# A change to a kernel

A Trainium2 kernel in raw Bass. Each change is traced through the code before it is run; then its result is given, and at the end why.

## The inputs

From the reference program:

~~~python
kernel_name = 'mk_adaln_attn_ffn_d2_seqx_r8_929da6'
~~~

The reference program's inputs, by name, type and shape:

~~~text
x: float32 [4, 256, 256]
fside_BxSxS_0: float32 [4, 256, 256]
cond_512: float32 [4, 64]
L0_cond_w: float32 [256]
L0_cond_u: float32 [256]
L0_attn_w_qkv: float32 [256, 768]
L0_attn_w_o: float32 [256, 256]
L0_attn_dw1: float32 [256, 1, 4, 128]
L0_attn_qkw: float32 [1, 4, 128, 4, 16]
L0_attn_dd_w: float32 [256, 1, 64]
L0_cond2_w: float32 [256]
L0_cond2_u: float32 [256]
L0_ffn_router_w: float32 [16, 256]
L0_ffn_w_gate: float32 [16, 256, 176]
L0_ffn_w_up: float32 [16, 256, 176]
L0_ffn_w_down: float32 [16, 176, 256]
L0_ffn_sh_gate: float32 [256, 704]
L0_ffn_sh_up: float32 [256, 704]
L0_ffn_sh_down: float32 [704, 256]
L0_ffn_sh_gate_w: float32 [256, 1]
L1_cond_w: float32 [256]
L1_cond_u: float32 [256]
L1_attn_wq: float32 [256, 256]
L1_attn_wk: float32 [256, 64]
L1_attn_wv: float32 [256, 64]
L1_attn_wo: float32 [256, 256]
L1_cond2_w: float32 [256]
L1_cond2_u: float32 [256]
L1_ffn_W1: float32 [8, 256, 512]
L1_ffn_b1: float32 [8, 512]
L1_ffn_W2: float32 [8, 512, 512]
L1_ffn_b2: float32 [8, 512]
L1_ffn_W3: float32 [8, 512, 256]
L1_ffn_b3: float32 [8, 256]
L1_ffn_Wg: float32 [256, 8]
L1_ffn_bg: float32 [8]
~~~

## The kernel

This version passes the check below. Parts that the changes do not touch are left out, as marked.

~~~python
from contextlib import ExitStack
import concourse.bass as bass
from concourse import mybir
import numpy as np
F32 = mybir.dt.float32
BF16 = mybir.dt.bfloat16
F16 = mybir.dt.float16
U32 = mybir.dt.uint32
ALU = mybir.AluOpType
ACT = mybir.ActivationFunctionType
X = mybir.AxisListType.X
P = 128
B, T, C = 4, 256, 256
NT = B * T
CT = C // P
TT = T // P
BANK = 512
N0, HD0 = 16, 16
# ... lines 19 to 33 left out
UNITS = (NT * 2 + E1 * (P - 1)) // P
PAIRS = (UNITS - E1) // 2
SINGLES = UNITS - 2 * PAIRS
TILES = PAIRS + SINGLES
SIZES = [2, 1] * 2 + [2, 1, 1] + [2, 1] * 2 + [2, 1, 1] + [2, 1]
assert SIZES.count(2) == PAIRS and SIZES.count(1) == SINGLES
UNIT0 = [sum(SIZES[:j]) for j in range(TILES + 1)]
TABLE_AT = [SIZES[:j].count(2) if n == 2 else PAIRS + SIZES[:j].count(1) for j, n in enumerate(SIZES)]
SLOTS = 2 * P
MADE = Y0N
ROW = C + 5
W1WORDS = CT * 512 + 4 * 512 + 4 * C
PIECES = 2 * E1
CHUNKS = W1WORDS // 2 // 512
CHUNKS_AT = ((0,), (1, 2), (3,), (4, 5), (6,), (7,))
TAU = NT // P
FIRST_LATE = 2 * B + 1
LATE = 4 * B - FIRST_LATE
# ... lines 52 to 59 stand in the diff
    def __init__(self, eng, own):
        self.eng, self.own, self.n = eng, own, 0
        self.last = None
    def __call__(self, ins):
        ins.then_inc(self.own, 1)
        self.n += 1
        self.last = (self.own, self.n)
    def tell(self, ins, sem, value):
        ins.then_inc(sem, 1)
        self.last = (sem, value)
    def settle(self):
        self.eng.wait_ge(*self.last)
def spread(ap, axis, n):
    shape = list(ap.shape)
    return ap.unsqueeze(axis).broadcast_to(shape[:axis] + [n] + shape[axis:])
def build(nc, d, out, slots0, made0, slots, split1, made1):
    ctx = ExitStack()
    with ctx:
# ... lines 78 to 90 left out
        ident = sb("ident", P)
# ... lines 92 to 101 left out
        at = [0]
# ... lines 103 to 115 left out
        at[0] = 0
        wqkv, dw1, qkw, ddw, wo0 = cut(CT, 3 * C), cut(CT, 512), cut(4, 64), cut(CT, 64), cut(CT, C)
        qk, v0 = cut(TT, 2, C), cut(TT, C)
        dd, mixw, sq, ms = cut(TT, 64), cut(TT, 4, 4, N0), cut(TT * 4, 2, N0), cut(TT * 4, 2)
# ... lines 120 to 126 left out
        qT, kTb = qkT[:, 0:CT], qkT[:, CT:]
        qwT, kwT = cut(2 * CT, T), cut(2 * CT, T)
        rankq, rankkT = cut(2, 384), cut(2, 384)
        diag_pre, diag_post = cut(4, TT * 2, P), cut(4, TT * 2, P)
# ... lines 131 to 136 left out
        at[0] = 0
# ... lines 138 to 149 left out
        table0_end, at[0] = at[0], table0_at
        mid0, midT0 = cut(2, I0), cut(2, 2, P)
        at[0] = max(at[0], table0_end)
        rows0_at = at[0]
        rows0 = cut(2, TAU, ROW0)
        rows0_end, at[0] = at[0], rows0_at
        x0, XT0, y0, act0 = cut(X0N, ROW0), cut(2, CT, P), cut(Y0N, C), cut(2, I0)
        at[0] = max(at[0], rows0_end)
# ... lines 158 to 160 left out
        tiles0_end, at[0] = at[0], wt0_at + 3 * W0WORDS
        shgu, shact = cut(CT, 2 * SH0), cut(2, 512)
        at[0] = max(at[0], tiles0_end)
        sum0_at = consts_at - TAU * C - TAU
        assert at[0] <= sum0_at
        at[0] = sum0_at
# ... lines 167 to 170 left out
        at[0] = consts_at
# ... lines 172 to 175 left out
        at[0] = hT_words
# ... lines 177 to 185 left out
        at[0] = 0
# ... lines 187 to 193 left out
        before, begin = cut1(2, E1 + 1), cut1(2, E1 + 1)
# ... lines 195 to 198 left out
        at[0] = hT_words
# ... lines 200 to 210 left out
        ps = ctx.enter_context(nc.psum_tensor("ps", [P, 8, BANK], F32))
        ld = {n: sem(f"loaded_{n}") for n in ("cond", "first", "x", "attn0", "moe0", "shared", "attn1", "moe1")}
        dve_own, act_own, pool_own = sem("dve_own"), sem("act_own"), sem("pool_own")
# ... lines 214 to 217 left out
        projected, evac_a, evac_d = sem("projected"), sem("evacuated_act"), sem("evacuated_dve")
        mix_ready, norm_in, norm_out = sem("mix_ready"), sem("norm_in"), sem("norm_out")
        s_ready, s_read = sem("scores_ready"), sem("scores_read")
# ... lines 221 to 224 left out
        dg_pre, dg_post = sem("diag_pre_ready"), sem("diag_post_ready")
# ... lines 226 to 250 left out
        XT_pe, XT_ready, h_split, w_picked = sem("tile_turned"), sem("XT_ready"), sem("hidden_split"), sem("slot_weights")
        out_summed = sem("out_summed")
        l_ready, l_read = sem("hidden_ready"), sem("hidden_read")
        y1_ready, y1_read = sem("y1_ready"), sem("y1_read")
        stacked, values_ready = sem("stacks_ready"), sem("values_ready")
        sig1_ready, cond1_ready = sem("sigmoid1_ready"), sem("conditioned1_ready")
        pads_ready, qkv1_pe, stack1_ready = sem("pads_ready"), sem("qkv1_ready"), sem("stacks1_ready")
        turn1_pe, turn1_read = sem("stacks1_turned"), sem("stacks1_turned_read")
        s1_pe, max1_done = sem("scores1_ready"), sem("scores1_max_done")
        turn2_pe, turn2_read = sem("maxed_queries_turned"), sem("maxed_queries_read")
        st1_pe, exp1_done, pv1_pe = sem("scores1T_ready"), sem("probs1T_ready"), sem("pv1_done")
        oraw_read, oturn_pe, onorm_done = sem("outputs1_read"), sem("outputs1_turned"), sem("outputs1_normed")
        fin1_pe, fin1_read, wo1_pe = sem("o1_turned"), sem("o1T_ready"), sem("wo1_done")
        def stored1(j):
            first_layer = (TILES0 + MADE - 1 - j % MADE) // MADE
            return 16 * (first_layer + sum(SIZES[i] for i in range(j % MADE, j + 1, MADE)))
        block = ctx.enter_context(nc.Block())
# ... lines 268 to 275 stand in the diff
            return (6 if tau < SHD_EARLY else 0) + tau // 2
        def rows_bank(q):
            return (7, 6, 4, 5)[q]
        def shared_banks(u, up=0):
            return (6, 2, 4)[u % 3] + up
        @block.sync
        def _(sp):
            def load(dst, src, s):
                sp.dma_start(dst, src).then_inc(s, 16)
            load(condv[:], d["cond"].partition_broadcast(P), ld["cond"])
            load(wu[:], d["wu"], ld["cond"])
            load(kT[:, :, 0:T], d["fT"][:, :, 0:T], ld["first"])
            load(kT[:, :, T:], d["fT"][:, :, T:], ld["x"])
            load(xT[:], d["xT"], ld["x"])
            load(ident[:], d["ident"], ld["x"])
            for dst, n in ((wqkv, "wqkv"), (dw1, "dw1"), (qkw, "qkw"), (ddw, "ddw"), (wo0, "wo0")):
                load(dst, d[n], ld["attn0"])
# ... lines 293 to 301 left out
            for e in range(E1 + 2):
                sp.dma_start(slots[e * REGION:(e + 1) * REGION].rearrange("(a r) c -> r a c", r=P),
                             spread(d["blank"], 1, REGION // P)).then_inc(slots_blank, 16)
            for e in range(E0 + 1):
                sp.dma_start(slots0[e * REGION:(e + 1) * REGION].rearrange("(a r) c -> r a c", r=P),
                             spread(d["blank0"], 1, REGION // P)).then_inc(blank0, 16)
# ... lines 308 to 417 left out
        def _(pool):
# ... lines 419 to 434 left out
            for b in range(B):
                pool.wait_ge(norm_in, b + 1)
                pool.tensor_tensor(ms, ms, spread(small[:, 40:42], 1, TT * 4), ALU.pow).then_inc(norm_out, 1)
# ... lines 438 to 467 left out
            for stage, taus in enumerate((range(HEAD), range(HEAD, HEAD + TT), range(HEAD + TT, TAU))):
# ... lines 469 to 483 left out
        def _(act):
# ... lines 485 to 500 left out
                act.activation(sig[:], xT[:, :, bass.ds(b * T, T)], ACT.Tanh, scale=0.5).then_inc(sig_ready, 1)
            act.wait_ge(ld["x"], 48)
            def outputs_turned(b):
                act.wait_ge(tail_pe, b * TAIL0 + 8)
                act.activation(oT.rearrange("p a t -> p (a t)"), ps[:, 3], ACT.Copy).then_inc(tail_act, 1)
            sigmoid_batch(0)
            act.wait_ge(c_dve, 8)
            act.activation(ek[:, :, T:], ek[:, :, T:], ACT.Exp).then_inc(c_act, 1)
            for b in range(B):
                for h in range(2):
                    act.wait_ge(projected, b * PROJ0 + 1 + h)
                    act.activation(hid[:, 2 * h:2 * h + 2].rearrange("p c t -> p (c t)"), ps[:, 6 + h],
                                   ACT.Gelu_apprx_tanh).then_inc(evac_a, 1)
                if b:
                    outputs_turned(b - 1)
                for tt in range(TT):
                    act.wait_ge(projected, b * PROJ0 + 4 + 3 * tt)
                    act.activation(v0[:, tt], ps[:, 1 + 2 * tt, 0:C], ACT.Copy).then_inc(evac_a, 1)
# ... lines 519 to 525 stand in the diff
                act.activation(rankq[:, 1], ps[:, 3, 0:384], ACT.Copy).then_inc(evac_a, 1)
                act.wait_ge(projected, b * PROJ0 + 21)
                act.activation(rankkT[:, 1], ps[:, 5, 0:384], ACT.Copy).then_inc(evac_a, 1)
                def exps(n):
                    s = n % 2
                    act.wait_ge(lmax, b * N0 + n + 1)
                    if n >= 2:
                        act.wait_ge(r_ready, b * N0 + n - 1)
                    if n >= 3:
                        act.wait_ge(h_done, b * N0 + n - 2)
                        act.wait_ge(t_ready, b * N0 + n - 2)
                    act.activation(prob[:, n % 3, 0:P], logit[:, s, 0:P], ACT.Exp, bias=nmax[:, s, 0:1], scale=-1.0,
                                   accum_out=rsum[:, s, 0:1])
                    act.activation(prob[:, n % 3, P:], logit[:, s, P:], ACT.Exp, bias=nmax[:, s, 1:2], scale=-1.0,
                                   accum_out=rsum[:, s, 1:2]).then_inc(p_exp, 1)
                def second_rank(n):
                    if n >= 2:
                        act.wait_ge(lmax, b * N0 + n - 1)
                    for tt, cols in enumerate((slice(0, P), slice(P, 384))):
                        ins = act.activation(second[:, n % 2, cols], rankq[:, 1, cols], ACT.Copy,
                                             scale=mixw[:, tt, 0, 3, n:n + 1])
                    ins.then_inc(second_ready, 1)
                def normalise(n):
                    act.wait_ge(r_ready, b * N0 + n + 1)
                    for tt, cols in enumerate((slice(0, P), slice(P, 384))):
                        ins = act.activation(prob[:, n % 3, cols], prob[:, n % 3, cols], ACT.Copy,
                                             scale=rinv[:, n % 2, tt:tt + 1])
                    ins.then_inc(p_norm, 1)
                def turn_out(n):
                    act.wait_ge(t_ready, b * N0 + n + 1)
                    if n >= 2:
                        act.wait_ge(pv_done, b * N0 + n - 1)
                    act.activation(probT[:, n % 2], ps[:, 2 + n % 2, 0:384], ACT.Copy).then_inc(t_read, 1)
                def diagonals_post(n):
                    if n >= 4:
                        act.wait_ge(pv_done, b * N0 + n - 3)
                    for tt in range(TT):
                        for i in range(2):
                            ins = act.activation(diag_post[:, n % 4, 2 * tt + i], ident[:], ACT.Copy,
# ... lines 565 to 571 stand in the diff
                    pair = (2 * p, 2 * p + 1)
                    if p:
                        turn_out(2 * p - 2)
                        turn_out(2 * p - 1)
                        diagonals_post(2 * p - 1)
                    for n in pair:
                        if n < N0:
                            exps(n)
                    for n in pair:
                        if n + 2 < N0:
                            second_rank(n + 2)
                    for n in pair:
                        if n < N0:
                            normalise(n)
                            if n % 2 == 0:
                                diagonals_post(n)
                    if p == 1:
                        exp_slice(2 * b + 1)
# ... lines 590 to 593 left out
                for i in range(2):
                    act.wait_ge(tail_pe, b * TAIL0 + 3 + i)
# ... lines 596 to 777 left out
        def _(dve):
# ... lines 779 to 781 left out
            cs(dve.tensor_reduce(small[:, 0:4], condv[:], X, ALU.add))
# ... lines 783 to 791 left out
            cs(dve.tensor_tensor(dec[:], spread(small[:, 24:32], 2, B), spread(small[:, 8:12], 1, 4 * CT), ALU.mult))
# ... lines 793 to 798 left out
            def slice_steps(n, nth, early=False, first=False):
# ... lines 800 to 810 left out
                def forward(out, src):
                    for c in range(CT):
                        st(dve.tensor_tensor_scan(out[:, c], rate(c, T), src[:, c, cols], 0.0, ALU.mult, ALU.add))
                def backward(back, src):
                    for c in range(CT):
                        last = (b + 1) * T - 1
                        st(dve.tensor_tensor_scan(back[:, c, T - 2::-1], src[:, c, last:last + 1 - T:-1], rate(c, T - 1),
                                                  0.0, ALU.add, ALU.mult))
                    done["scan"] = st.last
                def early_own_term():
# ... lines 821 to 824 left out
                    done["own"] = st.last
                def early_sums():
                    dve.wait_ge(*done["own"])
# ... lines 828 to 880 left out
            for step in slice_steps(0, 0, first=True):
                step()
# ... lines 883 to 889 left out
            st(dve.tensor_tensor(ekv[:, :, T:], ek[:, :, T:], kT[:, :, T:], ALU.mult))
            split = []
            def residual_first(b):
                dve.wait_ge(tail_pe, b * TAIL0 + 9)
                here = xT[:, :, b * T:(b + 1) * T]
                st.tell(dve.tensor_tensor(here, here, ps[:, 7].rearrange("p (m t) -> p m t", m=CT), ALU.add),
                        x_done, b + 1)
            def condition_rows(which, cols, act_done, done):
                dve.wait_ge(route_act, act_done)
                st.tell(dve.scalar_tensor_tensor(hT[:, :, cols], hT[:, :, cols], 1.0, fac[:, which, :, cols], ALU.add, ALU.mult),
                        h_ready, done)
            own_terms = [(i, c, cols) for i, cols in ((2, slice(T, NT)), (3, slice(0, NT))) for c in range(CT)]
            def own_term_bounded(n):
                i, c, cols = own_terms[n]
                return dve.tensor_scalar(fac[:, i, c, cols], kT[:, c, cols], wu[:, 1, i, c:c + 1], 30.0, ALU.add, ALU.min)
            for b in range(B):
                def scaled_qk(tt, event):
# ... lines 907 to 937 stand in the diff
                st.settle()
                for tt in range(TT):
                    q, k = heads(qk[:, tt, 0]), heads(qk[:, tt, 1])
                    st(dve.tensor_tensor(qw[:, tt].rearrange("p i (n h) -> p i n h", h=HD0), spread(q, 1, 2),
                                         spread(mixw[:, tt, 0, 0:2], 3, HD0), ALU.mult))
# ... lines 943 to 951 stand in the diff
                    st(dve.tensor_tensor(vs[:, tt, :, 1], v, spread(dd[:, tt, 48:64], 2, HD0), ALU.mult))
                    ins = dve.tensor_tensor(vk[:, tt].rearrange("p i (n h) -> p i n h", h=HD0), spread(v, 1, 2),
                                            spread(mixw[:, tt, 3, 2:4], 3, HD0), ALU.mult)
                    if tt:
                        st.tell(ins, values_ready, b + 1)
# ... lines 957 to 969 stand in the diff
                    dve.wait_ge(s_ready, b * N0 + n + 1)
                    dve.wait_ge(second_ready, b * N0 + n + 1)
                    if n >= 2:
                        dve.wait_ge(p_exp, b * N0 + n - 1)
                    for tt in range(TT):
                        ins = dve.scalar_tensor_tensor(logit[:, s, tiles[tt]], rankq[:, 0, tiles[tt]],
                                                       mixw[:, tt, 0, 2, n:n + 1], ps[:, s, tiles[tt]],
                                                       ALU.mult, ALU.add)
                    st.tell(ins, s_read, b * N0 + n + 1)
                def maximum(n):
                    s = n % 2
                    for tt in range(TT):
                        ins = dve.tensor_tensor_reduce(logit[:, s, tiles[tt]], logit[:, s, tiles[tt]],
# ... lines 983 to 994 stand in the diff
                        dve.wait_ge(h_done, b * N0 + n)
                    for i in range(2):
                        for tt in range(TT):
                            w = mixw[:, tt, 2, i, n:n + 1]
                            dst = mixq[:, i, tiles[tt]]
                            if n == 0:
                                ins = dve.tensor_scalar(dst, prob[:, n % 3, tiles[tt]], w, None, ALU.mult)
                            else:
                                ins = dve.scalar_tensor_tensor(dst, prob[:, n % 3, tiles[tt]], w, dst, ALU.mult, ALU.add)
                    st.tell(ins, h_done, b * N0 + n + 1)
                def invert(n):
# ... lines 1006 to 1017 stand in the diff
                        if p and 2 * p + 2 < N0:
                            diagonals_pre(2 * p + 2)
                        dve.wait_ge(s_read, b * N0 + 2 * p + 1)
                        first_rank(2 * p + 1)
                        maximum(2 * p)
                        dve.wait_ge(s_read, b * N0 + 2 * p + 2)
                    if p == N0 // 2:
                        for step in own[9:12]:
                            step()
                        if b + 1 < B:
                            condition_batch(b + 1, 0, b + 2)
                    if p:
                        mix(2 * p - 2)
                    else:
                        diagonals_pre(2)
                    if p < N0 // 2:
                        maximum(2 * p + 1)
# ... lines 1035 to 1037 left out
                    else:
                        diagonals_pre(3)
                    if p < N0 // 2:
                        invert(2 * p + 1)
                    if p and 2 * p + 3 < N0:
                        diagonals_pre(2 * p + 3)
                    for step in extra.get(p, []):
                        step()
                for i in range(2):
                    dve.wait_ge(tail_pe, b * TAIL0 + 1 + i)
                    st.tell(dve.tensor_copy(mixqT[:, i], ps[:, i, 0:384]), tail_dve, b * 3 + 1 + i)
                split = slice_steps(2 * b + 2, 2 * b + 2)
                for step in split[0:4]:
                    step()
                dve.wait_ge(tail_pe, b * TAIL0 + 6)
                made = [ps[:, 4 + tt].rearrange("p (n e h) -> p e n h", e=2, h=HD0) for tt in range(TT)]
                for tt in range(TT):
                    st(dve.scalar_tensor_tensor(heads(o_tok[:, tt]), spread(dd[:, tt, 32:48], 2, HD0), 1.0,
                                                made[tt][:, 0], ALU.add, ALU.mult))
                for i in range(2):
                    for tt in range(TT):
                        st(dve.tensor_tensor(heads(o_tmp[:, tt]), heads(ps[:, tt, i * C:(i + 1) * C]),
                                             spread(mixw[:, tt, 2, 2 + i], 2, HD0), ALU.mult))
# ... lines 1061 to 1067 left out
                dve.wait_ge(tail_pe, b * TAIL0 + 7)
# ... lines 1069 to 1076 left out
                for step in split[4:6]:
                    step()
            own_term_bounded(0)
            own_term_bounded(1)
            residual_first(B - 1)
            own_term_bounded(2)
            def below_maximum(lg, pr, mx, told):
                n = pr.shape[2]
                st(dve.tensor_reduce(mx, lg[:, :, 0:n], X, ALU.max))
                st.settle()
                st.tell(dve.tensor_tensor(pr, lg[:, :, 0:n], spread(mx, 2, n), ALU.subtract), route_dve, told)
            def shares(pr, mx, act_done):
                dve.wait_ge(route_act, act_done)
                st(dve.tensor_reduce(mx, pr, X, ALU.add))
# ... lines 1091 to 1093 left out
                st(dve.tensor_tensor(pr, pr, spread(mx, 2, pr.shape[2]), ALU.mult))
# ... lines 1095 to 1118 left out
            st(dve.tensor_reduce(mx0, top0[:, :, 0:K0], X, ALU.add))
# ... lines 1120 to 1124 left out
            st(dve.tensor_tensor(top0, top0, spread(mx0, 2, 8), ALU.mult))
# ... lines 1126 to 1129 left out
            for k in range(K0):
                st(dve.tensor_tensor(oh0[:, k], spread(iota[:], 1, TAU), spread(idf0[:, :, k], 2, E0), ALU.is_equal))
            st.settle()
            st(dve.tensor_reduce(sel0.rearrange("p a e -> p (a e)"), oh0.rearrange("p k a e -> p (a e) k"), X, ALU.add))
# ... lines 1134 to 1140 left out
            st(dve.tensor_tensor(place0, ranks, spread(iota_rows0[:], 1, TAU), ALU.add))
# ... lines 1142 to 1147 left out
            st(dve.tensor_reduce(slotf0.rearrange("p k a -> p (k a)"), placed0.rearrange("p k a e -> p (k a) e"), X,
# ... lines 1149 to 1167 left out
            st(dve.tensor_tensor(passed0, spread(ends0, 1, TILES0), spread(iota_tiles0[:], 2, E0), ALU.is_le))
            st.settle()
            st(dve.tensor_reduce(tile_e0, passed0, X, ALU.add))
            st(dve.tensor_tensor(mine0, passed0, spread(ends0, 1, TILES0), ALU.mult))
            st.settle()
            st(dve.tensor_reduce(tile_at0, mine0, X, ALU.max))
# ... lines 1174 to 1184 left out
            for u in range(2, SHUNITS):
                shared_mid(u)
                if u >= 6:
                    split[u]()
# ... lines 1189 to 1205 left out
            late = [step for n in range(FIRST_LATE, 4 * B) for step in slice_steps(n, n, early=True)]
            middle(0)
            for j in range(TILES0):
# ... lines 1209 to 1212 left out
                for step in late[j * len(late) // TILES0:(j + 1) * len(late) // TILES0]:
                    step()
# ... lines 1215 to 1231 left out
            def rotate(b):
# ... lines 1233 to 1238 left out
                c, s = spread(cosk, 2, 40), spread(sink, 2, 40)
# ... lines 1240 to 1271 left out
            def maxima(i, k):
# ... lines 1273 to 1279 left out
                dve.tensor_reduce(out, ps[:, at:at + 2].rearrange("p j (r s) -> p j r s", r=nr), X, ALU.max,
                                  negate=True).then_inc(max1_done, 1)
            def normalise(i):
# ... lines 1283 to 1288 left out
                for tt in range(TT):
# ... lines 1290 to 1292 left out
                    ins = dve.tensor_tensor(dst, o, spread(scale, 3, HD1), ALU.mult)
# ... lines 1294 to 1307 left out
            def logits1(part, bank, done, told):
                dve.wait_ge(route_pe, done)
                n = part.stop - part.start
                st(dve.tensor_tensor(lg1[:, part], ps[:, bank].rearrange("p (a n) -> p a n", n=64)[:, part, 0:E1],
                                     spread(bg1, 1, n), ALU.add))
                st.settle()
                below_maximum(lg1[:, part], pr1[:, part], mx1[:, part], told)
            def choose1(part):
                n = part.stop - part.start
                choose(pr1, top1, idf1, range(part.start, part.stop))
                for k in range(2):
                    st(dve.tensor_tensor(oh1[:, k, part], spread(iota1, 1, n), spread(idf1[:, part, k], 2, E1), ALU.is_equal))
# ... lines 1320 to 1330 left out
            def combine(part, told):
                n = part.stop - part.start
                for k in range(2):
                    st(dve.tensor_tensor(placed[:, k, part], oh1[:, k, part], spread(top1[:, part, k], 2, E1), ALU.mult))
# ... lines 1335 to 1345 left out
            def place_rows(part, done, told):
# ... lines 1347 to 1349 left out
                st(dve.tensor_tensor(place[:, part], ranks, spread(iota_rows[:, 0:E1], 1, n), ALU.add))
# ... lines 1351 to 1355 left out
                for k in range(2):
                    st(dve.tensor_reduce(slotf[:, k, part], placed[:, k, part], X, ALU.add))
# ... lines 1358 to 1437 left out
            st(dve.tensor_tensor(begun, spread(count, 2, TAU), spread(full_units, 1, E1), ALU.is_ge))
            st.settle()
            st(dve.tensor_reduce(pairs_of, begun[:, :, 1::2], X, ALU.add))
            st(dve.tensor_reduce(need, begun, X, ALU.add))
# ... lines 1442 to 1456 left out
            for kind, which in kinds:
                n = which.stop - which.start
                st(dve.tensor_tensor(passed[:, which], spread(before[:, kind], 1, n), spread(iota_tiles[:, which], 2, E1 + 1),
                                     ALU.is_le))
            st.settle()
            for kind, which in kinds:
                st(dve.tensor_tensor(mine[:, which], passed[:, which], spread(begin[:, kind], 1, which.stop - which.start),
                                     ALU.mult))
            st(dve.tensor_reduce(tile_e, passed[:, :, 1:], X, ALU.add))
            st.settle()
            st(dve.tensor_reduce(tile_at, mine, X, ALU.max))
# ... lines 1468 to 1474 left out
            def pick(j):
# ... lines 1476 to 1480 left out
                st(dve.scalar_tensor_tensor(picked[:, 0:n], spread(rows[:, 0:n, C + 4], 2, 2), tile_e[:, t:t + 1],
# ... lines 1482 to 1507 left out
        def _(pe):
            def mm(o, l, r, start=True, stop=True, shared=False):
                return pe.matmul(o, l, r, start=start, stop=stop, skip_group_check=shared)
            pe.wait_ge(ld["x"], 48)
            pe.wait_ge(ld["attn0"], 128)
            def hidden0(b):
                if b == 0:
                    for k in range(CT):
# ... lines 1516 to 1519 left out
                        for c in range(4):
                            ins = mm(ps[:, 6 + c // 2, (c % 2) * T:(c % 2 + 1) * T], dw1[:, k, c * P:(c + 1) * P],
                                     xc[:, k], k + c % 2 == 0, k == CT - 1, True)
                            if k and c % 2:
                                ins.then_inc(projected, 1)
# ... lines 1525 to 1527 left out
                for c in range(4):
# ... lines 1529 to 1531 left out
                    if c % 2:
                        ins.then_inc(projected, 1)
            def tokens0(b, tt):
                tok = slice(tt * P, (tt + 1) * P)
                for o, w in ((ps[:, 2 * tt], wqkv[:, :, 0:2 * C]), (ps[:, 2 * tt + 1, 0:C], wqkv[:, :, 2 * C:]),
                             (ps[:, 2 * tt + 1, C:C + 64], ddw)):
                    for k in range(CT):
                        ins = mm(o, xc[:, k, tok], w[:, k], k == 0, k == CT - 1)
                    if w is not ddw and w.shape[2] == C:
                        continue
                    ins.then_inc(projected, 1)
            def mixing0(b):
                pe.wait_ge(evac_a, b * EVA0 + 2)
                for t2 in range(TT):
                    for c in range(4):
                        ins = mm(ps[:, 6, t2 * 256 + c * 64:t2 * 256 + (c + 1) * 64],
                                 hid[:, c, t2 * P:(t2 + 1) * P], qkw[:, c])
                ins.then_inc(projected, 1)
            for b in range(B):
                if b == 0:
                    hidden0(b)
                    tokens0(b, 0)
                mixing0(b)
                tokens0(b, 1)
                for u in range(10):
# ... lines 1557 to 1588 stand in the diff
                        pe.wait_ge(s_read, b * N0 + 2 * p)
                    for tt, cols in enumerate((slice(0, P), slice(P, 384))):
                        for n in pair:
                            rows, g = slice(32 * (n % 4), 32 * (n % 4) + 32), n // 4
                            mm(ps[:, n % 2, cols], qsT[rows, g, tt * P:(tt + 1) * P], ksT[rows, g, 0:(tt + 1) * P],
                               tt == 0, False, True)
# ... lines 1595 to 1600 stand in the diff
                        for blk, (tt, s) in enumerate(CAUSAL):
                            for i in range(2):
                                ins = mm(ps[:, n % 2, blk * P:(blk + 1) * P], rankkT[:, i, blk * P:(blk + 1) * P],
                                         diag_pre[:, n % 4, 2 * s + i], False, blk == 2 and i == 1, True)
                        ins.then_inc(s_ready, 1)
                def turn(n):
                    pe.wait_ge(p_norm, b * N0 + n + 1)
                    if n >= 2:
                        pe.wait_ge(t_read, b * N0 + n - 1)
                    for blk in range(3):
                        ins = pe.transpose(ps[:, 2 + n % 2, blk * P:(blk + 1) * P],
                                           prob[:, n % 3, blk * P:(blk + 1) * P], ident[:])
                    ins.then_inc(t_ready, 1)
                def values(p):
                    pair = (2 * p, 2 * p + 1)
                    pe.wait_ge(t_read, b * N0 + 2 * p + 2)
                    if p == 0:
                        pe.wait_ge(values_ready, b + 1)
                    vals = vs.rearrange("p t n e h -> p t n (e h)")
                    for s in range(TT):
                        for n in pair:
                            at = n // 4 % 2 * T
                            o = ps[32 * (n % 4):32 * (n % 4) + 32, 4 + n // 8, at + s * P:at + T]
                            mm(o, vals[:, s, n], probT[:, n % 2, 2 * s * P:(2 + s) * P], s == 0, s == 1, True)
                    for n in pair:
                        pe.wait_ge(dg_post, b * N0 + n + 1)
                        pT = probT[:, n % 2]
                        d0 = diag_post[:, n % 4, 0:2].rearrange("p i j -> p (i j)")
                        d1 = diag_post[:, n % 4, 2:4].rearrange("p i j -> p (i j)")
                        last = n == N0 - 1
# ... lines 1631 to 1637 stand in the diff
                    if p:
                        turn(2 * p - 2)
                        turn(2 * p - 1)
                    if p + 1 < N0 // 2:
                        scores(p + 1)
                    if p:
                        values(p - 1)
                pe.wait_ge(h_done, b * N0 + N0)
                pe.wait_ge(s_read, b * N0 + N0)
                for i in range(2):
                    for blk in range(3):
                        ins = pe.transpose(ps[:, i, blk * P:(blk + 1) * P], mixq[:, i, blk * P:(blk + 1) * P], ident[:])
                    ins.then_inc(tail_pe, 1)
                pe.wait_ge(tail_act, b * 6 + 2)
                for i in range(2):
                    for blk in range(3):
                        src = (0, 256, 512)[blk] + i * P
                        ins = pe.transpose(ps[:, 2 + i, blk * P:(blk + 1) * P], mixk[:, src:src + P], ident[:])
                    ins.then_inc(tail_pe, 1)
                pe.wait_ge(tail_act, b * 6 + 3)
                for tt in range(TT):
                    for g in range(4):
                        pe.transpose(ps[:, 4 + tt, g * P:(g + 1) * P], owT[:, g, tt * P:(tt + 1) * P], ident[:])
# ... lines 1661 to 1669 left out
                for tt in range(TT):
                    terms = [(i, s) for i in range(2) for s in range(tt + 1)]
                    for j, (i, s) in enumerate(terms):
# ... lines 1673 to 1679 left out
                for k in range(CT):
                    for tt in range(TT):
                        ins = pe.transpose(ps[:, 3, (k * TT + tt) * P:(k * TT + tt + 1) * P],
                                           o_tok[:, tt, k * P:(k + 1) * P], ident[:])
                ins.then_inc(tail_pe, 1)
                if b + 1 < B:
                    tokens0(b + 1, 0)
                    pe.wait_ge(evac_a, (b + 1) * EVA0 + 2)
# ... lines 1688 to 1702 left out
            for q in range(TAU // 2):
                for half in range(2):
                    for k in range(CT):
                        tau = 2 * q + half
                        ins = pe.transpose(ps[:, 2 + q, half * C + k * P:half * C + (k + 1) * P],
                                           hT[:, k, tau * P:(tau + 1) * P], ident[:])
# ... lines 1709 to 1742 left out
            def turn_tile0(j):
# ... lines 1744 to 1746 left out
                for k in range(CT):
                    ins = pe.transpose(ps[:, j % 2, k * P:(k + 1) * P], x0[:, j % X0N, k * P:(k + 1) * P], ident[:])
# ... lines 1749 to 1758 left out
            def turn_mid(j):
# ... lines 1760 to 1762 left out
                for k in range(2):
                    ins = pe.transpose(ps[0:HALF0, 4 + j % 2, k * P:(k + 1) * P],
                                       mid0[:, j % 2, k * HALF0:(k + 1) * HALF0], ident[:])
# ... lines 1766 to 1791 left out
            def results_turned(b):
# ... lines 1793 to 1796 left out
                for m in range(CT):
                    for half in range(TT):
                        tau = 2 * b + half
                        terms = (results0(tau % G0N)[:, 0], results0(tau % G0N)[:, 1], sum0[:, tau])
                        for n, term in enumerate(terms):
                            ins = mm(ps[:, 4 + b % 2, m * T + half * P:m * T + (half + 1) * P],
                                     term[:, m * P:(m + 1) * P], ident[:], m + half + n == 0, n == 2, True)
# ... lines 1804 to 1829 left out
            def scores(i, k):
                b, half = divmod(i, 2)
                jp, kind = divmod(k, 3)
                if i:
                    pe.wait_ge(max1_done, 6 * i + k)
                elif k >= 2:
                    pe.wait_ge(max1_done, k - 1)
                if k == 0:
                    pe.wait_ge(turn1_read, i + 1)
                    if i:
                        pe.wait_ge(turn2_read, i)
                tt, r0, nr, n = (0, 0, REP, P) if kind == 0 else (1, 2 * (kind - 1), 2, T)
                for j in range(2):
                    o = ps[:, scores_bank(i, k) + j].rearrange("p (r s) -> p r s", r=nr)[:, :, n - P:n]
                    mm(o, identb[:], spread(causal[:], 1, nr), True, False, True)
                for r in range(nr):
                    for j in range(2):
                        at32 = 32 * (2 * jp + j)
                        rows = slice(at32, at32 + 24)
                        ins = mm(ps[:, scores_bank(i, k) + j, r * n:(r + 1) * n], qT1[rows, b % 2, half, r0 + r, tt * P:(tt + 1) * P],
                                 kT1[rows, b % 2, half, 0:n], False, r == nr - 1, True)
                ins.then_inc(s1_pe, 1)
# ... lines 1852 to 1861 left out
            def scoresT(i, k):
# ... lines 1863 to 1869 left out
                for j in range(2):
                    o = ps[:, 2 + j].rearrange("p (r t) -> p r t", r=nr)[:, :, 0:P]
                    mm(o, causal[:], spread(identb[:], 1, nr), True, False, True)
# ... lines 1873 to 1895 left out
            def turn_outputs(i):
# ... lines 1897 to 1903 left out
                for tt in range(TT):
                    for r in range(REP):
                        ins = pe.transpose(ps[:, 6 + tt, r * P:(r + 1) * P],
                                           oraw[:, i % 2, r // 2, (r % 2) * T + tt * P:(r % 2) * T + (tt + 1) * P],
                                           ident[:])
                ins.then_inc(oturn_pe, 1)
            def turn_o(b):
                pe.wait_ge(onorm_done, 2 * b + 2)
                for k in range(CT):
                    for tt in range(TT):
                        ins = pe.transpose(ps[:, 6, (k * TT + tt) * P:(k * TT + tt + 1) * P],
                                           otok1[:, b % 2, tt, k * P:(k + 1) * P], ident[:])
# ... lines 1916 to 1923 left out
            def turn_rows(q):
                for half in range(2):
                    for k in range(CT):
                        tau = 2 * q + half
                        ins = pe.transpose(ps[:, rows_bank(q), half * C + k * P:half * C + (k + 1) * P],
                                           hT[:, k, tau * P:(tau + 1) * P], ident[:])
# ... lines 1930 to 1945 left out
            for k in range(6):
                scores(0, k)
            turn_maxed(0)
            for i in range(2 * B):
                b, half = divmod(i, 2)
                more = i + 1 < 2 * B
                for k in range(6):
                    scoresT(i, k)
                    if more:
                        scores(i + 1, k)
# ... lines 1956 to 1980 left out
            def turn_combination(n):
                pe.wait_ge(comb_ready, 2 * n + 1)
                for tau in range(n * HEAD, (n + 1) * HEAD):
                    ins = pe.transpose(ps[0:E1, 5 + n, tau % HEAD * P:(tau % HEAD + 1) * P], comb1[:, tau],
                                       ident[:])
                ins.then_inc(combT_pe, 1)
            def base_rows(q):
                for half in range(2):
                    tok = slice(2 * q + half, NT, TAU)
                    for k in range(CT):
                        mm(ps[:, 2 + q, half * C + k * P:half * C + (k + 1) * P], xT[:, k, tok], ident[:],
# ... lines 1992 to 2035 left out
            def layer(j, n, src, nk, c):
                slots_in = slice(0, SIZES[j] * P)
                for m in range(4):
                    if c + m >= 4:
                        pe.wait_ge(l_read, c + m - 3)
                    for k in range(nk):
                        for a, b in ((0, 0), (0, 1), (1, 0)):
                            ins = mm(ps[:, m, slots_in], weights(j, a, n, k, slice(m * P, (m + 1) * P)), src[:, b, k, slots_in],
# ... lines 2044 to 2081 left out
def kernel(**inp):
# ... lines 2083 to 2109 left out
    arrays = {
        "xT": tiles(a["x"].reshape(NT, C).T), "fT": tiles(a["fside_BxSxS_0"].reshape(NT, C).T),
        "cond": a["cond_512"], "wu": np.ascontiguousarray(np.stack([column(w), column(u)], 1)),
        "ident": np.eye(P, dtype=f4), "identb": np.eye(P).astype(ml_dtypes.bfloat16),
# ... lines 2114 to 2150 left out
~~~

## The check

Each version is built for the chip and then run in the instruction-level simulator with its race detector on. The run must end, and the outputs must be finite and agree with the reference within bounds. A version can fail by a data race, a semaphore race, a deadlock, NaN or inf, wrong values, a read of memory that it has not written, or a refusal by the build. The simulator fills memory that was never written with NaN and refuses most reads of bytes that still belong to an earlier tile.

## Change 1, to the kernel above

~~~diff
--- before.py
+++ after.py
@@ -52,8 +52,9 @@
 DONE0 = (B - 1) * T
 HEAD = TAU // 2
 EARLY = FIRST_LATE + 1
-PROJ0, EVA0, EVD0, TAIL0 = 21, 13, 10, 9
+PROJ0, EVA0, EVD0, TAIL0 = 21, 16, 7, 9
 TURNS = [(0, 0), (0, 1), (0, 4), (1, 0), (1, 1), (1, 4), (0, 2), (0, 3), (1, 2), (1, 3)]
+TURNED_ACT, TURNED_DVE = (0, 1, 2, 3, 4, 5, 6, 8), (7, 9)
 CAUSAL = [(0, 0), (1, 0), (1, 1)]
 MASKED = -1.0e30
 class Steps:
@@ -268,8 +269,10 @@
         def turned(u):
             tt, kind = TURNS[u]
             return (qsT, ksT, qwT, kwT, qkT)[kind][:, :, tt * P:(tt + 1) * P]
+        def turned_at(u):
+            return {8: 2, 9: 4}.get(u, u)
         def turned_bank(u):
-            return ps[:, u % 8].rearrange("p (g t) -> p g t", g=4)
+            return ps[:, turned_at(u)].rearrange("p (g t) -> p g t", g=4)
         def scores_bank(i, k):
             return 2 * (k % 2) if i == 0 else 0
         def shared_down_bank(tau):
@@ -519,7 +522,7 @@
                     act.activation(dd[:, tt], ps[:, 1 + 2 * tt, C:C + 64], ACT.Tanh).then_inc(evac_a, 1)
                 if b == 0:
                     sigmoid_batch(1)
-                for u in range(0, 10, 2):
+                for u in TURNED_ACT:
                     act.wait_ge(projected, b * PROJ0 + 8 + u)
                     act.activation(turned(u), turned_bank(u), ACT.Copy).then_inc(evac_a, 1)
                 act.wait_ge(projected, b * PROJ0 + 19)
@@ -565,7 +568,7 @@
                                                  scale=mixw[:, tt, 3, i, n:n + 1])
                     ins.then_inc(dg_post, 1)
                 act.wait_ge(mix_ready, b + 1)
-                act.wait_ge(evac_a, b * EVA0 + 12)
+                act.wait_ge(evac_a, b * EVA0 + 15)
                 second_rank(0)
                 second_rank(1)
                 for p in range(N0 // 2 + 1):
@@ -907,31 +910,34 @@
                     dve.wait_ge(projected, b * PROJ0 + 3 + 3 * tt)
                     st(dve.tensor_scalar(qk[:, tt, 0], ps[:, 2 * tt, 0:C], HD0 ** -0.5, None, ALU.mult))
                     st.tell(dve.tensor_copy(qk[:, tt, 1], ps[:, 2 * tt, C:]), evac_d, b * EVD0 + event)
-                scaled_qk(0, 1)
-                if b:
-                    residual_first(b - 1)
-                dve.wait_ge(projected, b * PROJ0 + 5)
-                flat = mixw.rearrange("p t c i m -> p (t c) i m")
-                st.tell(dve.tensor_copy(mixw.rearrange("p t c i m -> p (t c i m)"), ps[:, 6]), evac_d, b * EVD0 + 2)
-                st.settle()
-                st(dve.tensor_tensor(sq, flat[:, :, 0:2], flat[:, :, 0:2], ALU.mult))
-                st.settle()
-                st(dve.tensor_reduce(ms, sq, X, ALU.add))
-                st.settle()
-                st.tell(dve.tensor_scalar(ms, ms, 1.0 / N0, 1e-6, ALU.mult, ALU.add), norm_in, b + 1)
-                scaled_qk(1, 3)
-                st.settle()
-                dve.wait_ge(evac_a, b * EVA0 + 6)
                 def heads(ap):
                     return ap.rearrange("p (n h) -> p n h", h=HD0)
-                for tt in range(TT):
+                def stack_heads(tt):
                     q, k = heads(qk[:, tt, 0]), heads(qk[:, tt, 1])
+                    dve.wait_ge(evac_a, b * EVA0 + 4 + 2 * tt)
                     st(dve.scalar_tensor_tensor(qs[:, tt, :, 0], spread(dd[:, tt, 0:16], 2, HD0), 1.0, q,
                                                 ALU.add, ALU.mult))
                     st(dve.tensor_copy(qs[:, tt, :, 1], q))
                     st(dve.tensor_copy(ks[:, tt, :, 0], k))
                     st.tell(dve.tensor_tensor(ks[:, tt, :, 1], k, spread(dd[:, tt, 16:32], 2, HD0), ALU.mult),
                             stacked, b * 4 + tt + 1)
+                scaled_qk(0, 1)
+                st.settle()
+                stack_heads(0)
+                if b:
+                    residual_first(b - 1)
+                dve.wait_ge(projected, b * PROJ0 + 5)
+                flat = mixw.rearrange("p t c i m -> p (t c) i m")
+                st.tell(dve.tensor_copy(mixw.rearrange("p t c i m -> p (t c i m)"), ps[:, 6]), evac_d, b * EVD0 + 2)
+                st.settle()
+                st(dve.tensor_tensor(sq, flat[:, :, 0:2], flat[:, :, 0:2], ALU.mult))
+                st.settle()
+                st(dve.tensor_reduce(ms, sq, X, ALU.add))
+                st.settle()
+                st.tell(dve.tensor_scalar(ms, ms, 1.0 / N0, 1e-6, ALU.mult, ALU.add), norm_in, b + 1)
+                scaled_qk(1, 3)
+                st.settle()
+                stack_heads(1)
                 dve.wait_ge(norm_out, b + 1)
                 st.tell(dve.tensor_tensor(flat[:, :, 0:2], flat[:, :, 0:2], spread(ms, 3, N0), ALU.mult),
                         mix_ready, b + 1)
@@ -943,9 +949,9 @@
                     st.tell(dve.tensor_tensor(kw[:, tt].rearrange("p i (n h) -> p i n h", h=HD0), spread(k, 1, 2),
                                               spread(mixw[:, tt, 1, 0:2], 3, HD0), ALU.mult),
                             stacked, b * 4 + tt + 3)
-                for u in range(1, 10, 2):
+                for at, u in enumerate(TURNED_DVE):
                     dve.wait_ge(projected, b * PROJ0 + 8 + u)
-                    st.tell(dve.tensor_copy(turned(u), turned_bank(u)), evac_d, b * EVD0 + 4 + u // 2)
+                    st.tell(dve.tensor_copy(turned(u), turned_bank(u)), evac_d, b * EVD0 + 4 + at)
                 for tt in range(TT):
                     v = heads(v0[:, tt])
                     st(dve.tensor_copy(vs[:, tt, :, 0], v))
@@ -957,13 +963,20 @@
                     else:
                         st(ins)
                 dve.wait_ge(projected, b * PROJ0 + 18)
-                st.tell(dve.tensor_copy(rankq[:, 0], ps[:, 2, 0:384]), evac_d, b * EVD0 + 9)
-                for step in split[6:9]:
+                st.tell(dve.tensor_copy(rankq[:, 0], ps[:, 2, 0:384]), evac_d, b * EVD0 + 6)
+                def diagonals_pre(n):
+                    if n >= 4:
+                        dve.wait_ge(s_ready, b * N0 + n - 3)
+                    dve.tensor_tensor(diag_pre[:, n % 4].rearrange("p (t i) j -> p t i j", t=TT),
+                                      spread(spread(ident[:], 1, 2), 1, TT), spread(mixw[:, :, 1, 2:4, n], 3, P),
+                                      ALU.mult).then_inc(dg_pre, 1)
+                for n in range(2):
+                    diagonals_pre(n)
+                dve.wait_ge(projected, b * PROJ0 + 20)
+                st.tell(dve.tensor_copy(rankkT[:, 0], ps[:, 4, 0:384]), evac_d, b * EVD0 + 7)
+                for step in split[6:8]:
                     step()
-                dve.wait_ge(projected, b * PROJ0 + 20)
-                st.tell(dve.tensor_copy(rankkT[:, 0], ps[:, 4, 0:384]), evac_d, b * EVD0 + 10)
-                st.settle()
-                dve.wait_ge(evac_a, b * EVA0 + 12)
+                st.settle()
                 tiles = (slice(0, P), slice(P, 384))
                 def first_rank(n):
                     s = n % 2
@@ -983,12 +996,6 @@
                                                        second[:, s, tiles[tt]], -1.0, 3.0e38, ALU.add, ALU.min,
                                                        nmax[:, s, tt:tt + 1])
                     st.tell(ins, lmax, b * N0 + n + 1)
-                def diagonals_pre(n):
-                    if n >= 4:
-                        dve.wait_ge(s_ready, b * N0 + n - 3)
-                    dve.tensor_tensor(diag_pre[:, n % 4].rearrange("p (t i) j -> p t i j", t=TT),
-                                      spread(spread(ident[:], 1, 2), 1, TT), spread(mixw[:, :, 1, 2:4, n], 3, P),
-                                      ALU.mult).then_inc(dg_pre, 1)
                 def mix(n):
                     dve.wait_ge(p_norm, b * N0 + n + 1)
                     if n % 2 or n == N0 - 2:
@@ -1006,12 +1013,8 @@
                     dve.wait_ge(p_exp, b * N0 + n + 1)
                     st.tell(dve.reciprocal(rinv[:, n % 2], rsum[:, n % 2]), r_ready, b * N0 + n + 1)
                 own = slice_steps(2 * b + 1, 2 * b + 1)
-                extra = {0: split[11:12] + own[0:1], 1: own[1:2], 2: own[2:3], 3: own[3:4], 4: own[4:5], 5: own[5:6],
+                extra = {0: split[8:12] + own[0:1], 1: own[1:2], 2: own[2:3], 3: own[3:4], 4: own[4:5], 5: own[5:6],
                          7: own[6:9]}
-                for n in range(2):
-                    diagonals_pre(n)
-                for step in split[9:11]:
-                    step()
                 for p in range(N0 // 2 + 1):
                     if p < N0 // 2:
                         first_rank(2 * p)
@@ -1557,32 +1560,18 @@
                     tt, kind = TURNS[u]
                     if u in (0, 3, 6, 8):
                         pe.wait_ge(stacked, b * 4 + 1 + (0, 3, 6, 8).index(u))
+                    if u == 2:
+                        pe.wait_ge(evac_d, b * EVD0 + 3)
                     if u == 8:
-                        pe.wait_ge(evac_a, b * EVA0 + 7)
+                        pe.wait_ge(evac_a, b * EVA0 + 9)
                     if u == 9:
-                        pe.wait_ge(evac_d, b * EVD0 + 4)
+                        pe.wait_ge(evac_a, b * EVA0 + 11)
                     src = (qs[:, tt].rearrange("p n e h -> p (n e h)"), ks[:, tt].rearrange("p n e h -> p (n e h)"),
                            qw[:, tt].rearrange("p i c -> p (i c)"), kw[:, tt].rearrange("p i c -> p (i c)"),
                            qk[:, tt].rearrange("p i c -> p (i c)"))[kind]
                     for g in range(4):
-                        ins = pe.transpose(ps[:, u % 8, g * P:(g + 1) * P], src[:, g * P:(g + 1) * P], ident[:])
+                        ins = pe.transpose(ps[:, turned_at(u), g * P:(g + 1) * P], src[:, g * P:(g + 1) * P], ident[:])
                     ins.then_inc(projected, 1)
-                pe.wait_ge(evac_a, b * EVA0 + 11)
-                pe.wait_ge(evac_d, b * EVD0 + 8)
-                for i in range(2):
-                    for tt in range(TT):
-                        for k in range(CT):
-                            ins = mm(ps[:, 2 + i, tt * P:P + tt * 2 * P], qwT[:, 2 * i + k, tt * P:(tt + 1) * P],
-                                     kTb[:, k, 0:(tt + 1) * P], k == 0, k == CT - 1)
-                    ins.then_inc(projected, 1)
-                for i in range(2):
-                    for s in range(TT):
-                        for k in range(CT):
-                            ins = mm(ps[:, 4 + i, s * 256:s * 256 + (2 - s) * P], kwT[:, 2 * i + k, s * P:(s + 1) * P],
-                                     qT[:, k, s * P:], k == 0, k == CT - 1)
-                    ins.then_inc(projected, 1)
-                pe.wait_ge(evac_a, b * EVA0 + 13)
-                pe.wait_ge(evac_d, b * EVD0 + 10)
                 def scores(p):
                     pair = (2 * p, 2 * p + 1)
                     if p:
@@ -1595,6 +1584,22 @@
                     for n in pair:
                         mm(ps[:, n % 2, 0:384].rearrange("p (a j) -> p a j", a=3)[:, 0::2], identb[:],
                            spread(causal[:], 1, 2), False, False, True)
+                pe.wait_ge(evac_a, b * EVA0 + 11)
+                scores(0)
+                pe.wait_ge(evac_a, b * EVA0 + 14)
+                for i in range(2):
+                    for tt in range(TT):
+                        for k in range(CT):
+                            ins = mm(ps[:, 2 + i, tt * P:P + tt * 2 * P], qwT[:, 2 * i + k, tt * P:(tt + 1) * P],
+                                     kTb[:, k, 0:(tt + 1) * P], k == 0, k == CT - 1)
+                    ins.then_inc(projected, 1)
+                pe.wait_ge(evac_d, b * EVD0 + 5)
+                for i in range(2):
+                    for s in range(TT):
+                        for k in range(CT):
+                            ins = mm(ps[:, 4 + i, s * 256:s * 256 + (2 - s) * P], kwT[:, 2 * i + k, s * P:(s + 1) * P],
+                                     qT[:, k, s * P:], k == 0, k == CT - 1)
+                    ins.then_inc(projected, 1)
                 def second_terms(p):
                     for n in (2 * p, 2 * p + 1):
                         pe.wait_ge(dg_pre, b * N0 + n + 1)
@@ -1631,7 +1636,8 @@
                         mm(ps[:, 6, 0:256], pT[:, 0:P], d0, n == 0, last, True)
                         mm(ps[:, 7, 0:256], pT[:, P:2 * P], d0, n == 0, last, True)
                         mm(ps[:, 7, 256:512], pT[:, 2 * P:], d1, False, last, True).then_inc(pv_done, 1)
-                scores(0)
+                pe.wait_ge(evac_a, b * EVA0 + 16)
+                pe.wait_ge(evac_d, b * EVD0 + 7)
                 for p in range(N0 // 2 + 1):
                     if p < N0 // 2:
                         second_terms(p)
~~~

### Trace

1. Hunks in order.
- Constants: EVA0 13→16, EVD0 10→7; TURNED_ACT has 8 entries, TURNED_DVE has (7, 9).
- `turned_at`: u=8→bank 2, u=9→bank 4, otherwise u.
- ACT: evacuates eight turns; its wait before `second_rank(0)` becomes evac_a +15.
- DVE: `stack_heads(tt)` is hoisted and waits evac_a +4+2tt; `stack_heads(0)` runs before the mixw copy.
- DVE turn copies tell evac_d +4, +5; rankq[:,0] tells +6, rankkT[:,0] tells +7. `diagonals_pre` moves earlier, split steps are regrouped, and a wait on evac_a +12 goes.
- PE turns: new wait evac_d +3 at u=2, evac_a +9 at u=8, evac_a +11 at u=9. `scores(0)` moves ahead of the rank matmuls; waits are renumbered.

2. ACT evac_a count per batch: hid gives 1, 2. For tt=0, v0 gives 3 and dd 4; for tt=1, 5 and 6. The turns u=0..6 give 7..13 and u=8 gives 14. Then rankq[:,1] gives 15 and rankkT[:,1] gives 16. Total 16 = EVA0. The old total was 6+5+2=13, so the printed increments account for the old constant.

3. DVE evac_d count per batch: scaled_qk(0) 1, mixw 2, scaled_qk(1) 3, u=7 4, u=9 5, rankq 6, rankkT 7. Total 7 = EVD0. `st.tell` increments once and its value only names the level. The old total was 3+5+2=10.

4. projected count: hidden 1, 2; tokens0(b,0) gives 3, 4; mixing 5; tokens0(b,1) 6, 7; turns 8..17; rank matmuls 18..21. In tokens0 the first item (2C columns) increments, wqkv's C columns do not, and ddw does. Waits of 8+u match turn u, and 18, 19, 20, 21 are unchanged. PROJ0 is 21.

5. Does DVE's `stack_heads(0)` see its inputs? It reads qk[:,0] behind `st.settle()` on evac_d b*7+1, and dd[:,0] behind evac_a b*16+4. `stack_heads(1)` waits +6. Both levels are as counted in step 2. ACT reaches +4 after hid, `outputs_turned(b-1)` and projected +4, none of which needs anything later on DVE in this batch: outputs_turned waits tail_pe b'*9+8. But `residual_first(b-1)`, waiting tail_pe +9, now follows `stack_heads(0)`. Does ACT or PE need x_done from it before reaching evac_a +4? Tail +9 comes from PE and wo0 reading oT; tokens0(b+1,0) is issued after the output turns, before wo0, and depends on xc, not on x_done. hidden0(b+1) lies in lines 1688-1702 or nearby. ACT's hid wait needs projected b+1 +1, and bank 6 and 7. `residual_first` reads bank 7, which wo0's product fills, while hidden0 writes banks 6 and 7. The old order had scaled_qk(0) before residual_first, needing projected +3, which PE issues after hidden (+1, +2) in count. The hid evacuations are complete on ACT independently of residual_first provided hidden's bank 7 was written before wo0's bank 7: PE waits evac_a (b+1)*EVA0+2 after tokens0, then writes wo0. So ACT has read hid before wo0 is written. dd for tt=0 needs projected +4, already issued by tokens0. No cycle.

6. qs/ks reuse across batches: `stack_heads(0)` for b+1 overwrites qs[:,0], ks[:,0], last read by PE turns u=0, 1 of batch b. DVE has since waited projected b*21+8+9 and later, and `st` writes after that, so it is ordered. Do qs/ks share space with something used in the tail? Their cuts are in left-out lines 120 to 126. They are `cut` sequentially with the other layer-0 attention buffers; some views may alias, e.g. qs with owT, mixk or vs. At hoisted time the tail's last reads are tail_pe +7 and +8 (o_tok turned). scaled_qk(0) of b+1 waits projected (b+1)*21+3, which PE raises after tail_pe +8's transposes and hence after all its earlier reads; matmuls complete in order. ACT tail reads feed PE's work. The move passes only `residual_first` and work after it, whose PE source is wo0, reading oT and wo0. An alias of qs with oT cannot be read from printed lines.

7. stacked: waits at u in (0,3,6,8) are b*4+1..4. Increments: stack_heads(0) 1, stack_heads(1) 2, kw tell tt+3 gives 3, 4. Same sequence. The src at u=2 is qk[:,0] (kind 4), and at u=5 qk[:,1], after stacked +2.

8. PE PSUM writes by turn. u=0→bank 0, which held tokens0(b,0) q/k: scaled_qk(0) read it, covered by stacked +1. u=1→bank 1: v0 and dd of tt=0 were read by ACT at +3, +4. stack_heads(0) waited evac_a +4 before telling stacked +1, which covers it. u=2→bank 2: q/k of tt=1, read by scaled_qk(1); the new wait evac_d +3 covers it. u=3→bank 3: v0/dd of tt=1, evac_a +6 via stack_heads(1) and stacked +2. u=4, 5→banks 4, 5: batch b-1 use was in the DVE o_tok work, before scaled_qk(0) in DVE order; DVE queue is in order, and stacked +1 comes after it. u=6→bank 6: mixw copy evac_d +2, followed on DVE by +3, waited. u=7→bank 7: hid read at evac_a +2, waited by mixing0; residual_first(b-1) read bank 7 on DVE before mixw, so before evac_d +3. This matters since `stack_heads(0)` now precedes the residual, yet u=0, 1 touch only banks 0, 1.

9. mixing0 writes bank 6 after evac_a +2, and tokens0(b,1) writes banks 2, 3. Bank 3 was read by outputs_turned(b-1) on ACT; PE wo0 already needed oT, so the read is finished. Bank 2 was last read in the previous tail by the DVE o_tok work. Neither depends on the hunk.

10. u=8 now goes to bank 2: u=2 evacuated by ACT at evac_a +9 (7+2). Matches. u=9 goes to bank 4: u=4 at +11. Matches. DVE reads turned_bank(9)=bank 4 after projected +17; ACT reads turned_bank(8)=bank 2 after +16. ACT in order: u=6 waits +14, u=8 waits +16. No cycle: PE u=8 needs ACT only through u=2, u=9 through u=4.

11. `scores(0)` reads qsT, ksT and writes banks 0 and 1. qsT comes from kinds 0: u=0, 3; ksT from u=1, 4. evac_a levels 7, 10, 8, 11. The wait +11 covers all four, and banks 0, 1 are evacuated at 7, 8. identb and causal were loaded with constants before. For p=0 there is no s_read wait. Old batch reading of banks 0, 1 was over before tokens0. The first write to each bank starts at tt=0 for its pair; n%2 separates banks, and the quadrant row-tile operands (32*(n%4)) differ for n=0 and n=1 but write different banks 0 and 1. Within bank 0, successive matmuls for n=0 use the same row tile; the mask matmul uses the full array, as before.

12. Row-tile concurrency against neighbours: the following rank matmuls write banks 2..5, so no shared bank. second_terms(0) continues bank 0/1 accumulation without start after the rank matmuls; their start clears bits only in banks 2..5, by the Trainium skill's PSUM page, whose zero region is a single bank. Partial sums in banks 0, 1 survive.

13. First rank group: qwT kinds 2: u=2? TURNS[6]=(0,2), [8]=(1,2) are qwT; [7]=(0,3), [9]=(1,3) are kwT; [2],[5] are qkT. It reads qwT (levels 13, 14), kTb/qkT (9, 12). Wait +14 covers all. Writes bank 2 (u=2 read at 9, u=8 read at 14) and bank 3 (u=3 read at 10). Second group reads kwT (evac_d 4, 5) and qT; wait evac_d +5. Writes bank 4 (u=4 at 11, u=9 at evac_d 5) and bank 5 (u=5 at 12). Covered.

14. rankq evacuations: DVE reads bank 2, ACT bank 3 at +19; DVE bank 4, ACT bank 5. PE then waits +16 and +7 before second_terms, which reads rankkT[:,0], rankkT[:,1]. Turn writes banks 2, 3 later; values writes 4..7. Bank 6 and 7: u=6 at 13 and u=7 at evac_d 4, covered.

15. ACT second_rank(0) reads rankq[:,1] after +15, exact writer. ACT's own rankkT copy (+16) precedes it in queue and is not an input. diag_post reads mixw and ident; WAR on `second` from the prior batch: DVE read it in maximum; ACT passed projected waits behind that.

16. DVE removed wait evac_a +12. What did it protect? first_rank reads rankq[:,0], DVE's own, told at evac_d +6; `st.settle()` after steps waits the last increment. If split[6:8] ran, settle is on their st sem, not evac_d. Does that order rankq[:,0]? first_rank also waits s_ready, which PE raises only after evac_d +7, transitively covering it. ACT's `second` comes via second_ready. rankkT goes only to PE. The removed wait has no orphan.

17. diagonals_pre(0), (1) moved before bank-4 evacuation. They write diag_pre slots 0, 1 and read mixw[...,1,2:4,n], told by mixw evac_d +2 and settled. Slots 0, 1 were last read by PE for n=12, 13 of b-1; the tail is past. Could diag_pre alias qw/kw, vs, or sq? In the cut list it follows rankkT directly and no printed reset of `at` intervenes. Same.

18. split steps: 6:9 → 6:8, 9:11 and 11:12 → 8:12 in extra[0]. Order 6..11 then own[0] is kept. Between 8, 9 and the rest now lie first_rank(0), first_rank(1), maximum, mix pieces. Steps with st.settle waiting on `st.last`: later st operations move last forward. `done["own"]` and `done["scan"]` handle named ones, but the body at 828-880 is left out. DVE completes in FIFO order, and the old code also interposed diagonals_pre and first_rank between 10 and 11. For b=0, split is from `split = []`, so slices are empty. exp_slice(2*b+1) on ACT at p==1 and sigmoid waits: ACT at p==0 needs exps from DVE maxima, both before extra[0]. exp_slice(2b+1) waits own's steps, at extra[0] or later, as before. An exp_slice(2b) needed by step 8 was triggered in the prior tail lines; ACT reaches it without DVE's step 8 unless left-out lines say otherwise. ACT at p=1's turn_out(0) needs t_ready, from PE, from p_norm: no dependence on split[8:12].

19. Does moving these steps pass a consumer? h_ready or c_dve told by split[8:12] could feed ACT between evac and p=1. ACT's printed path up to p=0 waits projected, evac_a, lmax, r_ready only; no c_dve wait. pool's waits are partly left out, but norm_in for b+1 comes after. No cycle is shown.

20. st.settle inside stack_heads: `dd` is not st. scaled_qk(1) then settle; last is (evac_d, b*7+3), exact. After diagonals_pre, which uses then_inc directly, st.last is unchanged. The turn copies tell evac_d 4+at: at=0, 1 → 4, 5, matching.

21. Deadlock check around PE u=2: needs evac_d +3, DVE scaled_qk(1) waits projected +6, issued before turns. DVE before it: residual_first(b-1) waits tail_pe 9, the wo0 product before mixing0(b). norm_in does not block it. PE u=6 needs stacked +3, which waits norm_out from pool. Fine.

22. Weighing: counts, banks and inputs close on printed lines. The riskiest new access is u=9 in bank 4, closed by `pe.wait_ge(evac_a, b * EVA0 + 11)`, next `scores(0)` before the rank products, closed by the same level. The residue is the shift of split steps 8..11, whose bodies are left out, and qs aliasing. The forecast is a pass.

Verdict before the run: it passes the check (chance of passing: 80 in 100).

### Result

The version passed the check. It also gave the right result on a Trainium2 chip.

## Why change 1 passed

A near version failed with a data race:

~~~text
PsumBankConflict: PSUM bank conflict (core 0): DVE READ(ps) and the earlier PE WRITE(ps) both use PSUM bank 2, partitions 0-31, and nothing orders them: the earlier instruction is PE instruction #39 and engine DVE is only synchronized with PE instructions through #24.
Prior Instruction I-8982 :  PE Matmult out=[dt.float32@ps_set+1280:[[4096, 128], [1, 128]]] in=[dt.float32@ident_set:[[128, 128], [1, 128]], dt.float32@arena_set+3712:[[31200, 128], [1, 128]]] start_tensor_calc=True stop_tensor_calc=True is_transpose=True tile_size=(128, 128) tile_position=(0, 0) 
[cut]
~~~

From that version to this one:

~~~diff
--- before.py
+++ after.py
@@ -1561,4 +1561,6 @@
                     if u in (0, 3, 6, 8):
                         pe.wait_ge(stacked, b * 4 + 1 + (0, 3, 6, 8).index(u))
+                    if u == 2:
+                        pe.wait_ge(evac_d, b * EVD0 + 3)
                     if u == 8:
                         pe.wait_ge(evac_a, b * EVA0 + 9)
~~~

The easiest place to break is PSUM bank 2 at turn u=2. Before the change, the `for tt in range(TT):` loop that stacked the heads ran after `scaled_qk(1, 3)`. `stacked` at b*4+1 therefore already showed that DVE had read bank 2.

Now `stack_heads(0)` runs before `scaled_qk(1, 3)`, so `stacked` b*4+1 proves only the bank 0 read and ACT's reads through evac_a +4. Turn u=2 takes its source from qk[:,0], writes bank 2 and has no `stacked` wait. `pe.wait_ge(evac_d, b * EVD0 + 3)` restores the order, because evac_d +3 is told by the second read of bank 2 in `scaled_qk(1, 3)`.

The near version differs only by that wait. Its message names a PE transpose at ps_set+1280, which is bank 2 (from 1024) plus 256, so g=2. Counted over the printed PE code of batch 0, instruction #39 is g=2 of turn u=2, and #24 is the matmul that raises `projected` to 6, the level `scaled_qk(1, 3)` waits for. So the DVE read of bank 2 is one of the two in `scaled_qk(1, 3)`. The message supplies the checker's rule. The Trainium skill's PSUM page says two engines must not access one bank and quadrant at once, and that the hardware does not arbitrate.

The other reuses are ordered too: bank 2 at u=8 by evac_a +9, bank 4 at u=9 by evac_a +11, and banks 0 and 1 for `scores(0)` by evac_a +11.

The trace in hindsight. The forecast was right. Step 8 decided it: it gives the old content of bank 2, its reader and the new evac_d +3 wait. Step 22 ranked u=9 in bank 4 as riskiest, while the near run shows u=2 in bank 2.

Step 18 is false where it says "between 8, 9 and the rest now lie first_rank(0), first_rank(1), maximum, mix pieces". `split[8:12]` runs as one block in `extra[0]`, so the interposed work lies between steps 7 and 8. At p=0, `mix` does not run, since it stands under `if p:`.

Step 19 is false where it says that ACT's printed path waits "projected, evac_a, lmax, r_ready only": `act.wait_ge(mix_ready, b + 1)` stands there too. DVE tells `mix_ready` before the moved split steps, so the conclusion is not changed. Step 20 is false where it speaks of "st.settle inside stack_heads": the body of `stack_heads` has no settle, and the `st.settle()` calls stand before its two calls.

Steps 5, 6, 9, 18 and 21 lean on left-out lines for the tail, aliasing or step bodies. The pass supports them in the simulator, and the chip run gave the right result for that run.

To carry over. When a producer is hoisted and signals earlier, list every PSUM bank whose readers its old semaphore level also covered, and check that each later writer of those banks is still ordered after the reader.
